# A change to a kernel

A Trainium2 kernel in raw Bass. Each change is traced through the code before it is run; then its result is given, and at the end why.

## The inputs

From the reference program:

~~~python
kernel_name = 'mk_prb_d2_jaxref_r8_0c3c84'
~~~

The reference program's inputs, by name, type and shape:

~~~text
L0_attn_x: float32 [8, 512, 128]
L0_attn_Q: float32 [64, 128, 16]
L0_attn_K: float32 [64, 128, 16]
L0_attn_V: float32 [64, 128, 16]
L0_attn_W: float32 [128, 64, 16]
L0_ffn_router_weight: float32 [32, 128]
L0_ffn_e_score_bias: float32 [32]
L0_ffn_gate_up_proj: float32 [32, 128, 128]
L0_ffn_down_proj: float32 [32, 128, 64]
L0_ffn_shared_gate_w: float32 [128, 128]
L0_ffn_shared_up_w: float32 [128, 128]
L0_ffn_shared_down_w: float32 [128, 128]
L1_attn_norm_w: float32 [128]
L1_attn_Wq: float32 [128, 128]
L1_attn_Wk: float32 [128, 64]
L1_attn_Wv: float32 [128, 64]
L1_attn_Wo: float32 [128, 128]
L1_attn_gate: float32 []
L1_attn_log_temperature: float32 []
L1_ffn_qweights: int32 [6, 128, 128]
L1_ffn_scales: float32 [6, 128, 8]
L1_ffn_biases: float32 [6, 128]
L1_ffn_lora_a: float32 [6, 32, 128]
L1_ffn_lora_b: float32 [6, 128, 32]
L1_ffn_ln_gamma: float32 [3, 128]
L1_ffn_ln_beta: float32 [3, 128]
~~~

## The kernel

This version passes the check below. Parts that the changes do not touch are left out, as marked.

~~~python
from contextlib import ExitStack
import concourse.bass as bass
from concourse import mybir
F32 = mybir.dt.float32
F32R = mybir.dt.float32r
BF16 = mybir.dt.bfloat16
I32 = mybir.dt.int32
U32 = mybir.dt.uint32
ACT = mybir.ActivationFunctionType
ALU = mybir.AluOpType
AX = mybir.AxisListType.X
P = 128
B, T, D = 8, 512, 128
TILES = T // P
# ... lines 15 to 18 left out
H1, KV1, HD1 = 4, 2, 32
QKV1 = (H1 + 2 * KV1) * HD1
# ... lines 21 to 32 left out
G = 4
ROUNDS0 = B * PAIRS
# ... lines 35 to 44 left out
RROWS = 3
# ... lines 46 to 56 left out
        self.eng, self.sem, self.base, self.n = eng, sem, base, 0
# ... lines 58 to 62 left out
def build(nc, a, out_dram):
    with ExitStack() as ctx:
        def sb(name, shape, dt=F32):
            return ctx.enter_context(nc.sbuf_tensor(name, shape, dt))
        def sem(name):
            return ctx.enter_context(nc.semaphore(name))
# ... lines 69 to 116 left out
        rinv1 = sb("rinv1", [P, H1 * TILES])
# ... lines 118 to 122 left out
        rrow = sb("rrow", [P, RROWS, T])
# ... lines 124 to 140 left out
        acc_cols = rrow[:, 2, :]
# ... lines 142 to 147 left out
        ss1 = sb("ss1", [P, G, TILES * (H1 + KV1)])
        rn1 = sb("rn1", [P, G, TILES * (H1 + KV1)])
# ... lines 150 to 162 left out
        flat_rrow = rrow[:, :, :].rearrange("p n t -> p (n t)")
# ... lines 164 to 178 left out
        QK = (H1 + KV1) * HD1
# ... lines 180 to 198 left out
        def qk_banks(n):
            if n < ROUNDS0 and n % PAIRS < 3:
                return [(bank[4], bank[5]), (bank[6], bank[5]), (bank[7], bank[6])][n % PAIRS]
            if n >= ROUNDS0 and (n - ROUNDS0) % G == 1:
                return bank[4], bank[5]
            return bank[6], bank[7]
        VALUE_BANKS = [6, 4, 5]
        VALUE_BANK_FIRST = [2, 3, 4, 5, 4, 7, 4, 7]
        def value_bank(b, f):
            return bank[VALUE_BANKS[f % 3]] if b else bank[VALUE_BANK_FIRST[f]]
        def logits_bank(b):
            return bank[5] if b else bank[7]
        def ffn_bank(g):
            return bank[4] if g == G - 1 else bank[g]
        def rows1_bank(g):
            return bank[3] if g == G - 1 else bank[7]
        LAST_Y_BANKS = [bank[6], bank[0]]
        LAST_ROWS_BANKS = [bank[1], bank[4]]
        LAST_SUMS_BANKS = [bank[5], bank[2]]
# ... lines 218 to 223 stand in the diff
        router_loaded = sem("router_loaded")
        ebias_loaded = sem("ebias_loaded")
        gu_loaded = sem("gu_loaded")
        lora_loaded = sem("lora_loaded")
        w1_loaded = sem("w1_loaded")
        w1_taken = sem("w1_taken")
        w_loaded = sem("w_loaded")
        ident_ready = sem("ident_ready")
        mask_ready = sem("mask_ready")
        pool_setup = sem("pool_setup")
        wqkv_hi_ready = sem("wqkv_hi_ready")
        wqkv_lo_ready = sem("wqkv_lo_ready")
        wqkv_rest_ready = sem("wqkv_rest_ready")
# ... lines 237 to 263 left out
        v_done = sem("v_done")
        v_taken = sem("v_taken")
        scored = sem("scored")
        max_ready = sem("max_ready")
        exp_done = sem("exp_done")
        rinv_ready = sem("rinv_ready")
        turned = sem("turned")
        pt_ready = sem("pt_ready")
        pt4_ready = sem("pt4_ready")
        scored1 = [sem(f"scored1_{c}") for c in range(NCH)]
        max1_ready = [sem(f"max1_ready{c}") for c in range(NCH)]
        exp1_done = [[sem(f"exp1_done{c}{h}") for h in range(2)] for c in range(NCH)]
        turned1 = [sem(f"turned1_{s}") for s in range(TURNS)]
# ... lines 277 to 282 stand in the diff
        rinv0_stored = sem("rinv0_stored")
        rrow0_loaded = [sem(f"rrow0_loaded{i}") for i in range(RROWS)]
        y_divided = sem("y_divided")
        w_out0_hi_ready = sem("w_out0_hi_ready")
        w_out0_lo_ready = sem("w_out0_lo_ready")
        w_out0_whole = sem("w_out0_whole")
        yt_hi_ready = sem("yt_hi_ready")
        yt_lo_ready = sem("yt_lo_ready")
        y_done = sem("y_done")
        y_ready = sem("y_ready")
        gu_done = sem("gu_done")
        silu_done = sem("silu_done")
        su_done = sem("su_done")
# ... lines 296 to 312 left out
        qkv1_ready = sem("qkv1_ready")
        ss1_ready = sem("ss1_ready")
        rn1_ready = sem("rn1_ready")
        qkn_ready = sem("qkn_ready")
        lin_done = sem("lin_done")
        var1_ready = sem("var1_ready")
        nmr_ready = sem("nmr_ready")
        zn_ready = sem("zn_ready")
        znt_done = sem("znt_done")
        gt_ready = sem("gt_ready")
        f_done = sem("f_done")
        h_ready = sem("h_ready")
        ffn_done = sem("ffn_done")
# ... lines 326 to 331 stand in the diff
        exp_count = max_count
        def score_bank(n, c):
            return SCORE_BANK[c]
        def score_bank1(k, c):
            if k % (2 * G) == 0:
                return [6, 0, 6][c]
            return 2 if k % (2 * G) == 1 and c == 0 else SCORE_BANK[c]
        def turn_count(n, s):
            return n * TURNS + s + 1
        def turned_rows1(k):
            return pt1 if k % 2 else pt
        block = ctx.enter_context(nc.Block())
        x_v = a["x"].rearrange("b (t p) d -> b p t d", p=P)
        out_v = out_dram.rearrange("b (t p) d -> b p t d", p=P)
        GROUPS = B // G
# ... lines 347 to 363 left out
        late_loads = [
            (down_raw[:, :, :], a["down"]), (w_out0[:, :, :], a["w_out0"]),
            (wqkv1[:, :], a["wqkv1"]), (norm_w[:, :], a["norm_w"]), (wo1[:, :], a["wo1"]),
            (gate1[:, :], a["gate1"].partition_broadcast(P)), (temp1[:, 0:1], a["temp1"].partition_broadcast(P)),
# ... lines 368 to 372 left out
        w1_loads = [(qw, a["qw"]), (bias_raw, a["bias_row"].partition_broadcast(P))]
        w1_loads += [(qs[g * GROUP:(g + 1) * GROUP, :, :], a["qs"][g, :, :].partition_broadcast(GROUP)) for g in range(D // GROUP)]
        W1_LOADS = 16 * len(w1_loads)
        @block.sync
        def _(sp):
            def load_x(b):
                sp.dma_start(x_all[:, b, :, :], x_v[b, :, :, :]).then_inc(x_loaded[b], 16)
            wqkv_v = a["wqkv"].rearrange("p (a b n) -> p a b n", a=3, n=P)
            half = TILES // 2
            sp.dma_start(x_all[:, 0, 0:half, :], x_v[0, :, 0:half, :]).then_inc(x_half_loaded, 16)
            sp.dma_start(x_all[:, 0, half:TILES, :], x_v[0, :, half:TILES, :]).then_inc(x_loaded[0], 16)
            for i, (ab, pairs) in enumerate(WQKV_PIECES):
                sp.dma_start(wqkv_raw[:, ab, pairs, :], wqkv_v[:, ab, pairs, :]).then_inc(wqkv_loaded[i], 16)
                if i == 1:
                    sp.dma_start(rw_raw, a["router"]).then_inc(router_loaded, 16)
            sp.dma_start(ebias[:, :], a["ebias"].partition_broadcast(P)).then_inc(ebias_loaded, 16)
            sp.dma_start(gu_raw[:, :, :], a["gu"]).then_inc(gu_loaded, 16)
            for dst, src in late_loads:
                sp.dma_start(dst, src).then_inc(w_loaded, 16)
            for b in range(1, B):
                load_x(b)
            def store_weights(b):
                sp.wait_ge(combt_ready, b + 1)
                sp.dma_start(weights[b, :, :].rearrange("e (t q) -> (e t) q", q=P), combt).then_inc(combt_stored, 16)
                sp.wait_ge(combt_stored, 16 * (b + 1))
            def spread_weights(b, u):
                m = b * (UNITS - 1) + u - 1
                if m >= CROWS:
                    sp.wait_ge(hm_ready, m - CROWS + 1)
                for h in range(2):
                    sp.dma_start(crow[h * I:(h + 1) * I, m % CROWS, :],
                                 weights[b, 2 * (u - 1) + h, :].partition_broadcast(I)).then_inc(crow_loaded[m % CROWS], 16)
            def store_sums(b):
                sp.wait_ge(rinv0_copied, b + 1)
                sp.dma_start(sums[b, :, :, :].rearrange("p h (t q) -> (p h t) q", q=P), rinv0_rows).then_inc(rinv0_stored, 16)
            def spread_sums0(b, p):
                n = b * PAIRS + p
                if n >= RROWS:
                    sp.wait_ge(y_divided, n - RROWS + 1)
                for h in range(2):
                    sp.dma_start(rrow[h * DQ:(h + 1) * DQ, n % RROWS, :], sums[b, p, h, :].partition_broadcast(DQ)).then_inc(rrow0_loaded[n % RROWS], 16)
            for b in range(B):
# ... lines 415 to 417 left out
                if b == B - 1:
                    for dst, src in lora_loads:
                        sp.dma_start(dst, src).then_inc(lora_loaded, 16)
                store_sums(b)
                spread_weights(b, 1 + CROWS)
                sp.wait_ge(rinv0_stored, 16 * (b + 1))
                for u in range(2, UNITS):
                    if u + CROWS < UNITS:
                        spread_weights(b, u + CROWS)
                    if u in SUMS_AFTER:
                        spread_sums0(b, SUMS_AFTER.index(u))
                if b == B - 2:
                    sp.wait_ge(hm_ready, (B - 1) * (UNITS - 1))
                    sp.wait_ge(y_divided, (B - 1) * PAIRS)
# ... lines 432 to 440 stand in the diff
                sp.dma_start(out_v[B - 1, :, t, :], x_all[:, B - 1, t, :]).then_inc(stored, 16)
            sp.wait_ge(stored, 16 * (B + 1))
        @block.gpsimd
        def _(pool):
            setup = Chain(pool, pool_setup, 0)
            pool.memset(mhalf[:, :], -0.5).then_inc(pool_setup, 1)
            setup.n += 1
            setup.step(pool.memset(ident[:, :], 0.0))
            pool.affine_select(out=ident[:, :], in_=ident[:, :], compare_op=ALU.not_equal, fill=1.0, base=0,
                               pattern=[[-1, P]], channel_multiplier=1).then_inc(ident_ready, 1)
            def inv_sqrt0(b):
                s = slice(b * TILES, (b + 1) * TILES)
                pool.wait_ge(var_ready, b + 2)
                pool.tensor_tensor(rstd[:, s], var[:, s], mhalf[:, s], ALU.pow).then_inc(rstd_ready, 1)
            def causal_pieces(later, hide, k):
                for h in range(P // k):
                    rows_h = slice(h * k, (h + 1) * k)
                    setup.step(pool.affine_select(out=later[rows_h, :, :], in_=later[rows_h, :, :], compare_op=ALU.is_ge, fill=1.0,
                                                  base=0, pattern=[[-k, P // k], [1, P]], channel_multiplier=-1))
                    setup.step(pool.affine_select(out=hide[rows_h, :], in_=hide[rows_h, :], compare_op=ALU.not_equal, fill=NEG,
                                                  base=0, pattern=[[-1, k]], channel_multiplier=1))
            setup.step(pool.memset(later0[:, :, :], 0.0))
            setup.step(pool.memset(hide0[:, :], 0.0))
            for half in range(2):
                s = slice(half * TILES // 2, (half + 1) * TILES // 2)
                pool.wait_ge(var_ready, half + 1)
                pool.tensor_tensor(rstd[:, s], var[:, s], mhalf[:, s], ALU.pow).then_inc(rstd_ready, 1)
            causal_pieces(later0, hide0, DQ)
# ... lines 469 to 476 stand in the diff
            def divide_pair(b, p):
                n = b * PAIRS + p
                pool.wait_ge(rrow0_loaded[n % RROWS], 32 * (n // RROWS + 1))
                pool.wait_ge(y_ready, n + 1)
                pool.tensor_tensor(yt[:, p, :], yt[:, p, :], rrow[:, n % RROWS, :], ALU.mult).then_inc(y_divided, 1)
            def low_part(b, u):
                pool.wait_ge(hi_ready, b * UNITS + u + 1)
                pool.tensor_tensor(hm_lo[u % 3], sg[u % 3], hm_hi[u % 3].bitcast(F32), ALU.subtract).then_inc(pool_lo_ready, 1)
            def units(b):
                for u in POOL_LO:
                    low_part(b, u)
                    for p in POOL_LO[u]:
                        divide_pair(b, p)
# ... lines 490 to 551 left out
            for b in range(B):
# ... lines 553 to 559 left out
                if b == B - 2:
                    join_w_out0()
                    pool.wait_ge(rinv_ready, (B - 1) * PAIRS + 2)
                    second_layer_weights()
            for q in range(GROUPS):
# ... lines 565 to 573 left out
                def inv_norms(g, half):
                    c = slice(half * TILES // 2 * (H1 + KV1), (half + 1) * TILES // 2 * (H1 + KV1))
                    pool.wait_ge(ss1_ready, n0 + g + 1)
                    pool.tensor_tensor(rn1[:, g, c], ss1[:, g, c], mhalf[:, 0:TILES // 2 * (H1 + KV1)], ALU.pow).then_inc(rn1_ready, 1)
                def norm_qk(g):
                    pool.wait_ge(rn1_ready, 2 * (n0 + g) + 2)
                    rn = rn1[:, g, :].rearrange("p (t h) -> p t h", t=TILES)
                    setup.step(pool.tensor_tensor(rn[:, :, 0:H1], rn[:, :, 0:H1], temp1[:, 1:2].unsqueeze(1).to_broadcast([P, TILES, H1]), ALU.mult))
                    qv = qkv1[g][:, :, 0:H1 * HD1].rearrange("p t (h d) -> p t h d", d=HD1)
                    kv = qkv1[g][:, :, H1 * HD1:QK].rearrange("p t (h d) -> p t h d", d=HD1)
                    pool.tensor_tensor(qv, qv, rn[:, :, 0:H1].unsqueeze(3).to_broadcast([P, TILES, H1, HD1]), ALU.mult)
                    kn_v = kn1[g].rearrange("p t (h r d) -> p t h r d", r=H1 // KV1, d=HD1)
                    for r in range(H1 // KV1):
                        last = pool.tensor_tensor(kn_v[:, :, :, r, :], kv,
                                                  rn[:, :, H1:H1 + KV1].unsqueeze(3).to_broadcast([P, TILES, KV1, HD1]), ALU.mult)
# ... lines 589 to 609 left out
                inv_sqrt(1, 1)
                norm_qk(0)
                inv_sqrt(1, 2)
                inv_sqrt(1, 3)
                inv_norms(1, 0)
                add_rows1(3)
                inv_sqrt(2, 0)
                inv_sqrt(2, 1)
                inv_sqrt(2, 2)
                inv_sqrt(2, 3)
                inv_norms(1, 1)
                norm_qk(1)
                for g in range(2, G):
                    inv_norms(g, 0)
# ... lines 624 to 634 stand in the diff
        def _(act):
            def load_table(func):
                act.activation(table_out[:, :], mhalf[:, 0:1], func)
            act.wait_ge(pool_setup, 1)
            load_table(ACT.Exp)
            def high_wqkv(i):
                ab, pairs = WQKV_PIECES[i]
                act.wait_ge(wqkv_loaded[i], 16)
                act.activation(wqkv_hi[:, ab, pairs, :], wqkv_raw[:, ab, pairs, :], ACT.Copy).then_inc(wqkv_hi_ready, 1)
            high_wqkv(0)
            for half in range(2):
                c = slice(half * T // 2, (half + 1) * T // 2)
                act.wait_ge(tr_done, half + 1)
                act.activation(xt_hi[:, 0, c], bank[4 + half][:, 0:T // 2], ACT.Copy).then_inc(xt_hi_ready, 1)
# ... lines 649 to 696 left out
            def exps1(k, c, h):
                act.wait_ge(max1_ready[c], k + 1)
                if k:
                    act.wait_ge(turned1[4 if c == 2 else 2 * c + h], k)
                if c == 0 and k >= 2:
                    act.wait_ge(rinv_ready, ROUNDS0 + k - 1)
                for t in CHUNKS[c]:
                    w, o, s = P * (t + 1), SCORE_COL[t], slice(h * TILES + t, h * TILES + t + 1)
                    last = act.activation(probs[:, h * HALF + PROB[t]:h * HALF + PROB[t] + w], bank[score_bank1(k, c) + h][:, o:o + w],
                                          ACT.Exp, bias=mneg[:, s], accum_out=rsum[:, k % 2, s])
                last.then_inc(exp1_done[c][h], 1)
            def take_tile1_1(k):
                act.wait_ge(turned1[4], k + 1)
                act.activation(turned_rows1(k)[:, :, 0:2, 1, :], turn_bank1(k, 4).rearrange("p (h j q) -> p h j q", h=2, q=P), ACT.Copy).then_inc(pt1_ready[4], 1)
            def take_turned1(k, s):
# ... lines 712 to 718 stand in the diff
                act.wait_ge(rinv0_turned, b + 1)
                act.activation(rinv0_rows, SUMS[0:PAIRS * 2 * TILES, 0:P], ACT.Copy).then_inc(rinv0_copied, 1)
            def copy_y(n):
                act.wait_ge(y_done, n + 1)
                act.activation(yt[:, n % PAIRS, :], bank[6], ACT.Copy).then_inc(y_ready, 1)
            def high_rows(b, p):
                act.wait_ge(y_divided, b * PAIRS + p + 1)
                act.activation(yt_hi[p], yt[:, p, :], ACT.Copy).then_inc(yt_hi_ready, 1)
            def high_part(n, u):
                if u:
                    act.wait_ge(hm_ready, n // UNITS * (UNITS - 1) + u)
                else:
                    act.wait_ge(su_done, n + 1)
# ... lines 732 to 745 left out
            def first_layer(b):
# ... lines 747 to 754 left out
                for p in range(PAIRS):
# ... lines 756 to 763 left out
                    elif b:
# ... lines 765 to 785 left out
                for u in range(UNITS):
# ... lines 787 to 789 left out
                    if b == B - 1:
                        if u in ROWS1_AFTER:
                            act.wait_ge(y_done, ROUNDS0)
# ... lines 793 to 832 left out
            for q in range(GROUPS):
# ... lines 834 to 878 left out
                round_q(ROUNDS0 + n0, 1.0)
# ... lines 880 to 883 left out
                round_k(ROUNDS0 + n0)
# ... lines 885 to 893 left out
                def copy_y1(g):
                    act.wait_ge(y_done, ROUNDS0 + n0 + g + 1)
# ... lines 896 to 898 left out
                round_q(ROUNDS0 + n0 + 1, 1.0)
                round_k(ROUNDS0 + n0 + 1)
                exps1(2 * n0, 1, 1)
                exps1(2 * n0, 1, 0)
                for g in range(G):
                    ka = 2 * (n0 + g)
                    kb = ka + 1
                    if g:
                        take_tile1_1(ka - 1)
                        if q == 0 and g > 1:
                            take_turned1(ka - 1, 2)
                        if g + 1 < G:
                            round_k(ROUNDS0 + n0 + g + 1)
                    if g:
                        exps1(ka, 1, 1)
                        exps1(ka, 1, 0)
                        exps1(ka, 2, 0)
                        exps1(ka, 2, 1)
                    exps1(kb, 0, 1)
                    exps1(kb, 0, 0)
                    if g == 0:
                        take_turned1(ka, 1)
                        take_turned1(ka, 2)
                        exps1(ka, 2, 0)
# ... lines 923 to 929 stand in the diff
                    exps1(kb, 1, 1)
                    if g == 0:
                        take_tile1_1(ka)
                    exps1(kb, 2, 0)
                    exps1(kb, 2, 1)
                    if g + 1 < G:
                        exps1(kb + 1, 0, 0)
                        exps1(kb + 1, 0, 1)
                    if g + 2 < G:
                        round_q(ROUNDS0 + n0 + g + 2, 1.0)
                take_tile1_1(2 * (n0 + G) - 1)
                if q + 1 < GROUPS:
                    load_table(ACT.Gelu)
                    take_ht(q + 1, 0)
                if q + 1 == GROUPS:
# ... lines 945 to 951 stand in the diff
                take_sums1(n0 + G - 1)
                if q + 1 < GROUPS:
                    take_ht(q + 1, 1)
        @block.vector
        def _(dve):
            chain = Chain(dve, dve_chain, 0)
            def stats0(b):
                dve.wait_ge(x_loaded[b], 16)
                for t in range(TILES):
                    last = dve.bn_stats(stats[:, b * TILES + t, :], x_all[:, b, t, :])
                chain.step(last)
            def variances0(b):
                s = slice(b * TILES, (b + 1) * TILES)
# ... lines 965 to 1062 left out
                    last = dve.tensor_reduce(mneg_h[:, :, t], psum[:, b:b + 2, o:o + P * (t + 1)], AX, ALU.max, negate=True)
                last.then_inc(max_ready, 1)
            def invert_sums(rnd):
                p = rnd % PAIRS
                dve.wait_ge(exp_done, rnd * NCH + NCH)
                dve.reciprocal(rinv0[:, p * 2 * TILES:(p + 1) * 2 * TILES], rsum[:, rnd % 2, :]).then_inc(rinv_ready, 1)
            def take_turned1(k, steps):
                for s in steps:
                    dve.wait_ge(turned1[s], k + 1)
                    dve.tensor_copy(turned_rows1(k)[:, s % 2, :, 3 - s // 2, :], turn_bank1(k, s).rearrange("p (j q) -> p j q", q=P)).then_inc(pt1_ready[s], 1)
            def row_maxima1(k, c):
                dve.wait_ge(scored1[c], k + 1)
                for t in CHUNKS[c]:
                    b, o = score_bank1(k, c), SCORE_COL[t]
# ... lines 1077 to 1084 stand in the diff
                dve.reciprocal(rinv1[:, k % 2 * 2 * TILES:(k % 2 + 1) * 2 * TILES], rsum[:, k % 2, :]).then_inc(rinv_ready, 1)
            def first_variances(half):
                s = slice(half * TILES // 2, (half + 1) * TILES // 2)
                dve.wait_ge(x_loaded[0] if half else x_half_loaded, 16)
                for t in range(TILES)[s]:
                    last = dve.bn_stats(stats[:, t, :], x_all[:, 0, t, :])
                chain.step(last)
                for t in range(TILES)[s]:
                    last = dve.bn_aggr(mv[:, t, :], stats[:, t, :])
                chain.step(last)
                dve.tensor_scalar(var[:, s], mv[:, s, 1], EPS, None, ALU.add).then_inc(var_ready, 1)
            for half in range(2):
                first_variances(half)
            first_norm_rows()
# ... lines 1099 to 1139 left out
            def first_layer(b):
# ... lines 1141 to 1162 left out
                for u in range(UNITS):
# ... lines 1164 to 1183 left out
                    elif u == LORA_AFTER:
# ... lines 1185 to 1214 left out
            for q in range(GROUPS):
# ... lines 1216 to 1219 left out
                def sum_squares(g):
                    chain.step(dve.tensor_reduce(ss1[:, g, :].rearrange("p (t h) -> p t h", t=TILES), sq1[g].rearrange("p t (h d) -> p t h d", d=HD1), AX, ALU.add))
# ... lines 1222 to 1253 left out
                rest_q(ROUNDS0 + n0, 1.0)
                stats1(q, 2, 1)
                add_hidden(1, 2)
                rest_k(ROUNDS0 + n0)
# ... lines 1258 to 1267 left out
                rest_q(ROUNDS0 + n0 + 1, 1.0)
                row_maxima1(2 * n0 + 1, 0)
                rest_k(ROUNDS0 + n0 + 1)
                def add_attention(g, n0=n0):
                    dve.wait_ge(rows_done, n0 + g + 1)
                    dve.tensor_tensor(x_all[:, n0 + g, :, :].rearrange("p t d -> p (t d)"), rows1_bank(g), xn1[g].rearrange("p t d -> p (t d)"),
                                      ALU.add).then_inc(rows_ready, 1)
                for g in range(G):
                    ka = 2 * (n0 + g)
                    kb = ka + 1
                    if g:
                        if q or g == 1:
                            take_turned1(ka - 1, [2])
                        if g + 1 < G:
                            rest_q(ROUNDS0 + n0 + g + 1, 1.0)
                        row_maxima1(ka, 1)
                    if g:
                        row_maxima1(ka, 2)
# ... lines 1286 to 1292 stand in the diff
                        take_ffn(G - 1)
                        row_maxima1(ka, 2)
                    row_maxima1(kb, 1)
                    if g == 0:
                        for h in range(2):
                            dve.wait_ge(exp1_done[2][h], ka + 1)
                    row_maxima1(kb, 2)
                    if g == 0:
                        invert_sums1(ka)
                    take_turned1(kb, [0])
                    if kb == 2 * B - 1:
                        take_turned1(kb, [1, 2])
                        invert_sums1(kb)
                        take_turned1(kb, [3])
# ... lines 1307 to 1310 left out
                    elif q + 1 < GROUPS:
                        dve.wait_ge(rows_ready, n0 + 1)
                        norm_rows1(n0 + G, 0)
                    if g:
                        add_attention(g - 1)
                    take_turned1(kb, [1])
                    invert_sums1(kb)
                    take_turned1(kb, [3])
                    if q == 0 and 0 < g < G - 1:
                        b = B - 3 + g
                        dve.wait_ge(x1_ready, b + 1)
                        row_stats(b, x_all[:, b, :, :], x1_var_ready)
                if q + 1 == GROUPS:
# ... lines 1324 to 1334 stand in the diff
                        dve.tensor_tensor(x[:, c], LAST_ROWS_BANKS[half][:, c], past[:, c], ALU.add).then_inc(rows_ready, 1)
                    break
                take_turned1(2 * (n0 + G) - 1, [2])
                dve.wait_ge(rows_ready, n0 + 2)
                norm_rows1(n0 + G, 1)
                if q + 1 < GROUPS:
                    dve.wait_ge(rows_ready, n0 + G - 1)
# ... lines 1342 to 1348 stand in the diff
                add_attention(G - 1)
                if q + 1 < GROUPS:
                    dve.wait_ge(rows_ready, n0 + G)
                    norm_rows1(n0 + G, G - 1)
                    stats1(q + 1, 0, 2)
        @block.tensor
        def _(pe):
            mm = nc.tensor.matmul
            K = dict(skip_group_check=True)
            def transpose_rows(dst, src):
                for t in range(TILES):
                    last = nc.tensor.transpose(dst[:, t * P:(t + 1) * P], src[:, t, :], ident[:, :])
                return last
# ... lines 1362 to 1366 left out
            def add_lora():
                pe.wait_ge(lora_loaded, 16 * len(lora_loads))
                pe.wait_ge(rinv0_copied, B)
                pe.wait_ge(y_ready, ROUNDS0)
# ... lines 1371 to 1380 left out
            def project_values(b, fills):
                for f in fills:
# ... lines 1383 to 1390 left out
                    elif f >= 3:
                        pe.wait_ge(v_taken, b * FILLS + f - 2)
                    elif f:
# ... lines 1394 to 1418 left out
            def product1(k, c, t, part):
# ... lines 1420 to 1423 left out
                for h in range(2):
                    r = slice((2 * (k % 2) + h) * HD1, (2 * (k % 2) + h + 1) * HD1)
# ... lines 1426 to 1438 left out
                return tile_products1(k, 1, 0)
            def masks1(k, c, first=False):
                return masks(score_bank1(k, c), c, first)
            def turn1(k, s):
                blocks(turn_bank1(k, s), s).then_inc(turned1[s], 1)
            def turn_blocks(rnd, s):
                blocks(turn_bank(rnd, s), s).then_inc(turned, 1)
            def blocks(dst, s):
                part = [(s % 2, 3, j) for j in range(4)] if s < 2 else [(s % 2, 2, j) for j in range(3)] + [(s % 2, 0, 0)]
                if s == 4:
                    part = [(h, 1, j) for h in range(2) for j in range(2)]
                for i, (h, t, j) in enumerate(part):
                    v = h * HALF + PROB[t] + j * P
# ... lines 1452 to 1458 stand in the diff
                pe.wait_ge(pt_ready, (b + 1) * PAIRS * (TURNS - 1))
                nc.tensor.transpose(SUMS[0:PAIRS * 2 * TILES, 0:P], rinv0[:, :], ident[:, :]).then_inc(rinv0_turned, 1)
            def weigh_values(Y, heads, m):
                for k in range(TILES):
                    first = max(k, 1)
                    for i, (rows_t, v) in enumerate(heads):
                        c = i * m
                        last = mm(Y[c:c + m, first * P:T], v(k), rows_t[:, k, first:TILES, :].rearrange("p t q -> p (t q)"),
                                  start=(k == 0), stop=(k == TILES - 1), tile_position=(0, c), **K)
                for i, (rows_t, v) in enumerate(heads):
                    c = i * m
                    last = mm(Y[c:c + m, 0:P], v(0), rows_t[:, 3, 2, :], start=False, stop=True, tile_position=(0, c), **K)
                last.then_inc(y_done, 1)
# ... lines 1472 to 1499 left out
            def project_last_out(i):
                pe.wait_ge(w_out0_whole, 1)
                pe.wait_ge(y_divided, (B - 1) * PAIRS + 2 * i + 2)
# ... lines 1503 to 1567 left out
            def slot(n):
# ... lines 1569 to 1577 left out
                elif b:
# ... lines 1579 to 1619 left out
            def units(b):
# ... lines 1621 to 1632 left out
                for u in range(2, UNITS):
# ... lines 1634 to 1645 left out
                    elif u == LORA_AFTER:
                        add_lora()
                    elif u in TURN1_AFTER:
# ... lines 1649 to 1704 left out
            for q in range(GROUPS):
                n0 = q * G
                def turn_q(g):
                    pe.wait_ge(qkn_ready, n0 + g + 1)
                    transpose_rows(qk_banks(ROUNDS0 + n0 + g)[0], qkv1[g][:, :, 0:H1 * HD1]).then_inc(qk_done, 1)
                def turn_k(g):
                    transpose_rows(qk_banks(ROUNDS0 + n0 + g)[1], kn1[g]).then_inc(qk_done, 1)
                def weigh_batch(g):
                    v1 = (H1 + KV1) * HD1
                    for s in range(TURNS):
                        pe.wait_ge(pt1_ready[s], 2 * (n0 + g) + 2)
                    weigh_values(bank[6],
                                 [((pt, pt1)[j][:, h, :, :, :], lambda k, c=v1 + j * HD1: qkv1[g][:, k, c:c + HD1]) for j in range(2) for h in range(2)], HD1)
                def weigh_tile(half, t, keys):
                    v1 = (H1 + KV1) * HD1
                    for k in keys:
                        for i in range(H1):
                            c = v1 + i // 2 * HD1
                            rows_t = (pt, pt1)[i // 2][:, i % 2, :, :, :]
                            last = mm(LAST_Y_BANKS[half][i * HD1:(i + 1) * HD1, t * P:(t + 1) * P], qkv1[G - 1][:, k, c:c + HD1],
                                      rows_t[:, k, t, :] if t else rows_t[:, 3, 2, :], start=(k == 0), stop=(k == t), tile_position=(0, i * HD1), **K)
                    return last
                def project_qkv(g):
                    pe.wait_ge(ht_ready[g], q + 1)
                    if g:
                        pe.wait_ge(qkv1_ready, n0 + g)
                    elif q == 0:
                        pe.wait_ge(acc_copied, B)
                    else:
                        pe.wait_ge(y_divided, ROUNDS0 + n0)
                        pe.wait_ge(rows_ready, n0 - 1)
                    o = psum[:, 6:8, :].rearrange("p b n -> p (b n)")
                    for t in range(TILES):
                        last = mm(o[:, t * QKV1:(t + 1) * QKV1], ht[g][:, t * P:(t + 1) * P], wqkv1[:, :], start=True, stop=True)
                    last.then_inc(qkv1_done, 1)
                def turn_norm(k, g):
                    if g > 1:
                        pe.wait_ge(gt_ready, (q * BLOCKS + k) * G + g - 1)
# ... lines 1743 to 1749 stand in the diff
                    last.then_inc(znt_done, 1)
                def lin_out(k, g):
                    pe.wait_ge(gt_ready, (q * BLOCKS + k) * G + g + 1)
                    mm(bank[g], lin[:, 2 * k + 1, :], gt[g], start=True, stop=True).then_inc(f_done, 1)
                def last_out(g, half):
                    pe.wait_ge(gt_ready, (q * BLOCKS + BLOCKS - 1) * G + g + 1)
                    if half == 0:
                        mm(ffn_bank(g), bias_on[0:96, :], bias_bf[0:96, NLIN - 1, :].unsqueeze(1).to_broadcast([96, TILES, D]), start=True, stop=False, **K)
                    for t in range(half * TILES // 2, (half + 1) * TILES // 2):
                        c = slice(t * P, (t + 1) * P)
                        mm(ffn_bank(g)[:, c], ht[g][:, c], ident[:, :], is_transpose=True, start=False, stop=False, **K)
                        last = mm(ffn_bank(g)[:, c], gt[g][:, c], lin[:, NLIN - 1, :], start=False, stop=True, **K)
                    if half:
# ... lines 1763 to 1793 left out
                turn_norm(1, 1)
                pe.wait_ge(qkv1_ready, n0 + G)
                turn_q(0)
                if q == 0:
                    turn_acc(B - 1)
                lin_in(q, 2, 0)
                lin_out(1, 1)
                turn_norm(1, 2)
                if q == 0:
                    pe.wait_ge(x1_ready, B)
                turn_k(0)
                lin_in(q, 2, 1)
                turn_norm(1, 3)
# ... lines 1807 to 1813 stand in the diff
                        last = mm(rows1_bank(g)[:, c], y1t[g][:, c], wo1[:, :], start=True, stop=True)
                    last.then_inc(rows_done, 1)
                def last_rows(half):
                    pe.wait_ge(y_divided, ROUNDS0 + B + half)
                    lo, hi = LAST_TILES[half]
                    for t in range(lo, hi):
                        c = slice(t * P, (t + 1) * P)
                        last = mm(LAST_ROWS_BANKS[half][:, c], y1t[G - 1][:, c], wo1[:, :], start=True, stop=True)
                    last.then_inc(rows_done, 1)
                def finish(k):
                    turn1(k, 1)
                    pe.wait_ge(pt1_ready[4], k)
                    output_rows(G - 2)
                    pe.wait_ge(exp1_done[1][0], k + 1)
                    turn1(k, 2)
                    pe.wait_ge(pt1_ready[0], k + 1)
                    pe.wait_ge(pt1_ready[1], k + 1)
                    weigh_tile(0, 3, range(0, 2))
                    pe.wait_ge(exp1_done[1][1], k + 1)
                    turn1(k, 3)
                    for h in range(2):
                        pe.wait_ge(exp1_done[2][h], k + 1)
                    turn1(k, 4)
                    weigh_tile(0, 3, range(2, 4))
                    pe.wait_ge(pt1_ready[2], k + 1)
# ... lines 1839 to 1845 stand in the diff
                    last.then_inc(sums_turned, 1)
                    pe.wait_ge(pt1_ready[4], k + 1)
                    weigh_tile(1, 1, range(2)).then_inc(y_done, 1)
                    last_rows(0)
                    last_rows(1)
                lin_in(q, 2, 2)
                lin_in(q, 2, 3)
                turn_norm(2, 0)
                turn_norm(2, 1)
                pe.wait_ge(qk_lo_ready, (ROUNDS0 + n0) * 2 + 2)
                tile_products1(2 * n0, 0, 3)
                masks1(2 * n0, 0).then_inc(scored1[0], 1)
                last_out(0, 0)
# ... lines 1859 to 1873 left out
                def first_pair(k):
# ... lines 1875 to 1881 left out
                    pe.wait_ge(qk_lo_ready, (ROUNDS0 + n0 + 1) * 2 + 1)
# ... lines 1883 to 1892 left out
                def even_pair(k, g):
# ... lines 1894 to 1903 left out
                    masks1(k + 1, 0).then_inc(scored1[0], 1)
                    if g + 1 < G:
                        pe.wait_ge(qk_lo_ready, (ROUNDS0 + n0 + g + 1) * 2 + 1)
                    weigh_batch(g - 1)
                    pe.wait_ge(exp1_done[1][1], k + 1)
                    turn1(k, 1)
                    if g + 1 < G:
                        pe.wait_ge(qk_lo_ready, (ROUNDS0 + n0 + g + 1) * 2 + 2)
                    else:
                        pe.wait_ge(rows_ready, n0 + g - 1)
                    turn1(k, 3)
                    pe.wait_ge(exp1_done[1][0], k + 1)
                    turn1(k, 0)
# ... lines 1917 to 1923 stand in the diff
                        pe.wait_ge(pt1_ready[1], k)
                    else:
                        for h in range(2):
                            pe.wait_ge(exp1_done[0][h], k + 1)
                    masks1(k, 1, True)
                    if g + 1 < G:
                        pe.wait_ge(qk_lo_ready, (ROUNDS0 + n0 + g + 1) * 2 + 2)
                        if g:
                            for h in range(2):
                                pe.wait_ge(exp1_done[0][h], k + 1)
                        else:
                            pe.wait_ge(pt1_ready[2], k)
                            pe.wait_ge(pt1_ready[3], k)
                        products_beside(k).then_inc(scored1[1], 1)
                    else:
                        tile_products1(k, 1, 2)
                        tile_products1(k, 1, 0).then_inc(scored1[1], 1)
                    if g:
# ... lines 1942 to 1948 stand in the diff
                    tile_products1(k, 2, 1)
                    masks1(k, 2).then_inc(scored1[2], 1)
                    if g + 1 < G:
                        masks1(k + 1, 0).then_inc(scored1[0], 1)
                    if g:
                        pe.wait_ge(y_ready, copied1(n0 + g - 1))
                    else:
                        for h in range(2):
                            pe.wait_ge(exp1_done[2][h], k)
                        turn1(k - 1, 4)
                    for h in range(2):
                        pe.wait_ge(exp1_done[0][h], k + 1)
                    turn1(k, 0)
# ... lines 1962 to 1991 left out
                if q + 1 < GROUPS:
                    turn_rows(q + 1, 0)
                if q + 1 == GROUPS:
                    break
                pe.wait_ge(pt1_ready[4], 2 * (n0 + G))
                turn_sums1(n0 + G - 1)
# ... lines 1998 to 2004 left out
def kernel(**inputs):
# ... lines 2006 to 2041 left out
    for name, v in lay.items():
        v = _np.ascontiguousarray(v)
        arrays[f"in_{name}"] = v
        args[name] = nc.dram_tensor(f"in_{name}", v.shape, _mybir.dt.from_np(v.dtype), kind="ExternalInput").ap()
    out = nc.dram_tensor("out_rows", (B, T, D), F32, kind="ExternalOutput").ap()
# ... lines 2047 to 2049 left out
~~~

## The check

Each version is built for the chip and then run in the instruction-level simulator with its race detector on. The run must end, and the outputs must be finite and agree with the reference within bounds. A version can fail by a data race, a semaphore race, a deadlock, NaN or inf, wrong values, a read of memory that it has not written, or a refusal by the build. The simulator fills memory that was never written with NaN and refuses most reads of bytes that still belong to an earlier tile.

## Change 1, to the kernel above

~~~diff
--- before.py
+++ after.py
@@ -218,6 +218,8 @@
         LAST_TILES = [(2, 4), (0, 2)]
         def copied1(n):
             return ROUNDS0 + n - n // G
+        def spread1(n):
+            return n - n // G + 1
         x_loaded = [sem(f"x_loaded{i}") for i in range(B)]
         x_half_loaded = sem("x_half_loaded")
         wqkv_loaded = [sem(f"wqkv_loaded{i}") for i in range(4)]
@@ -277,6 +279,8 @@
         pt1_ready = [sem(f"pt1_ready{s}") for s in range(TURNS)]
         spread_ready = sem("spread_ready")
         sums_turned = sem("sums_turned")
+        rinv1_stored = sem("rinv1_stored")
+        rrow1_loaded = sem("rrow1_loaded")
         rrow_ready = sem("rrow_ready")
         rinv0_turned = sem("rinv0_turned")
         rinv0_copied = sem("rinv0_copied")
@@ -326,6 +330,7 @@
         ffn_ready = sem("ffn_ready")
         stored = sem("stored")
         sums = nc.dram_tensor("sums", (B, PAIRS, 2, TILES * P), F32).ap()
+        sums1 = nc.dram_tensor("sums1", (B, H1 * TILES, P), F32).ap()
         weights = nc.dram_tensor("weights", (B, E, TILES * P), F32).ap()
         def max_count(n, c):
             return n * NCH + c + 1
@@ -432,9 +437,20 @@
                     for dst, src in w1_loads:
                         sp.dma_start(dst, src).then_inc(w1_loaded, 16)
                     sp.wait_ge(wf_ready, 1)
+            def spread_sums1(n):
+                sp.wait_ge(rinv_ready, ROUNDS0 + 2 * n + 2)
+                sp.dma_start(sums1[n, :, :].rearrange("r q -> q r"), rinv1[:, :], allow_slow_non_contiguous=True).then_inc(rinv1_stored, 16)
+                sp.wait_ge(y_divided, ROUNDS0 + n)
+                sp.wait_ge(rinv1_stored, 16 * spread1(n))
+                for h in range(H1):
+                    sp.dma_start(rrow[h * HD1:(h + 1) * HD1, 0, :], sums1[n, h * TILES:(h + 1) * TILES, :].rearrange("t q -> (t q)").partition_broadcast(HD1)).then_inc(rrow1_loaded, 16)
             for b in range(B - 1):
+                if b % G == 0:
+                    spread_sums1(b)
                 sp.wait_ge(rows_ready, b + 1)
                 sp.dma_start(out_v[b, :, :, :], x_all[:, b, :, :]).then_inc(stored, 16)
+                if b % G < G - 2:
+                    spread_sums1(b + 1)
             for half in range(2):
                 t = slice(*LAST_TILES[half])
                 sp.wait_ge(rows_ready, B + half)
@@ -469,8 +485,8 @@
             pool.memset(corr[:, :, E:E + 2], GONE).then_inc(mask_ready, 1)
             def spread_sums1(n):
                 pool.wait_ge(rinv_ready, ROUNDS0 + 2 * n + 2)
-                if n:
-                    pool.wait_ge(sums_turned, n)
+                if n // G:
+                    pool.wait_ge(sums_turned, n // G)
                 heads = rinv1[:, :].rearrange("p (h t) -> p t h", h=H1)
                 pool.tensor_copy(spread[:, :, :].rearrange("p t (h m) -> p t h m", h=H1),
                                  heads.unsqueeze(3).to_broadcast([P, TILES, H1, HD1])).then_inc(spread_ready, 1)
@@ -624,11 +640,12 @@
                     inv_norms(g, 1)
                     norm_qk(g)
                 for g in range(G):
-                    spread_sums1(n0 + g)
+                    if g == G - 1:
+                        spread_sums1(n0 + g)
                     if q == 0 and 0 < g < G - 1:
                         inv_sqrt1(B - 3 + g)
                     if g < G - 1:
-                        pool.wait_ge(rrow_ready, n0 + g + 1)
+                        pool.wait_ge(rrow1_loaded, 16 * H1 * spread1(n0 + g))
                         pool.wait_ge(y_ready, copied1(n0 + g + 1))
                         pool.tensor_tensor(y1t[g], y1t[g], rrow[:, 0, :], ALU.mult).then_inc(y_divided, 1)
         @block.scalar
@@ -712,7 +729,7 @@
                 act.wait_ge(turned1[s], k + 1)
                 act.activation(turned_rows1(k)[:, s % 2, :, 3 - s // 2, :], turn_bank1(k, s).rearrange("p (j q) -> p j q", q=P), ACT.Copy).then_inc(pt1_ready[s], 1)
             def take_sums1(n):
-                act.wait_ge(sums_turned, n + 1)
+                act.wait_ge(sums_turned, n // G + 1)
                 act.wait_ge(y_divided, ROUNDS0 + n)
                 act.activation(rrow[:, 0, :], SUMS, ACT.Copy).then_inc(rrow_ready, 1)
             def take_sums0(b):
@@ -923,7 +940,7 @@
                         exps1(ka, 2, 1)
                     if g:
                         copy_y1(g - 1)
-                        take_sums1(n0 + g - 1)
+                        take_turned1(ka, 2)
                     if g:
                         take_tile1_1(ka)
                     exps1(kb, 1, 0)
@@ -945,7 +962,7 @@
                     first, second = (slice(lo * P, hi * P) for lo, hi in LAST_TILES)
                     act.wait_ge(y_done, ROUNDS0 + B)
                     act.activation(y1t[G - 1][:, first], LAST_Y_BANKS[0][:, first], ACT.Copy).then_inc(y_ready, 1)
-                    act.wait_ge(sums_turned, B)
+                    act.wait_ge(sums_turned, GROUPS)
                     act.wait_ge(y_divided, ROUNDS0 + B - 1)
                     act.activation(rrow[:, 0, second], LAST_SUMS_BANKS[1][:, second], ACT.Copy).then_inc(rrow_ready, 1)
                     break
@@ -1077,8 +1094,10 @@
                     last = dve.tensor_reduce(mneg_h[:, :, t], psum[:, b:b + 2, o:o + P * (t + 1)], AX, ALU.max, negate=True)
                 last.then_inc(max1_ready[c], 1)
             def invert_sums1(k):
-                if k % 2 == 0 and k:
-                    dve.wait_ge(spread_ready, k // 2)
+                if k % (2 * G) == 0 and k:
+                    dve.wait_ge(spread_ready, k // (2 * G))
+                elif k % 2 == 0 and k:
+                    dve.wait_ge(rinv1_stored, 16 * spread1(k // 2 - 1))
                 for c in range(NCH):
                     for h in range(2):
                         dve.wait_ge(exp1_done[c][h], k + 1)
@@ -1286,7 +1305,7 @@
                         if g + 1 < G:
                             rest_k(ROUNDS0 + n0 + g + 1)
                         row_maxima1(kb, 0)
-                        take_turned1(ka, [1, 0, 2, 3])
+                        take_turned1(ka, [1, 0, 3])
                         invert_sums1(ka)
                     else:
                         take_turned1(ka, [0, 3])
@@ -1324,11 +1343,11 @@
                     x, past = (v.rearrange("p t d -> p (t d)") for v in (x_all[:, B - 1, :, :], xn1[G - 1]))
                     cols = [slice(lo * P, hi * P) for lo, hi in LAST_TILES]
                     y = y1t[G - 1]
-                    dve.wait_ge(sums_turned, B)
+                    dve.wait_ge(sums_turned, GROUPS)
                     dve.wait_ge(y_ready, copied1(B) + 1)
                     dve.tensor_tensor(y[:, cols[0]], y[:, cols[0]], LAST_SUMS_BANKS[0][:, cols[0]], ALU.mult).then_inc(y_divided, 1)
                     dve.wait_ge(y_done, ROUNDS0 + B + 1)
-                    dve.wait_ge(rrow_ready, B)
+                    dve.wait_ge(rrow_ready, GROUPS)
                     dve.tensor_tensor(y[:, cols[1]], LAST_Y_BANKS[1][:, cols[1]], rrow[:, 0, cols[1]], ALU.mult).then_inc(y_divided, 1)
                     for half, c in enumerate(cols):
                         dve.wait_ge(rows_done, n0 + G + half)
@@ -1342,7 +1361,7 @@
                     norm_rows1(n0 + G, G - 2)
                     stats1(q + 1, 0, 0)
                 dve.wait_ge(y_done, ROUNDS0 + n0 + G)
-                dve.wait_ge(rrow_ready, n0 + G)
+                dve.wait_ge(rrow_ready, q + 1)
                 dve.tensor_tensor(y1t[G - 1], bank[6], rrow[:, 0, :], ALU.mult).then_inc(y_divided, 1)
                 if q + 1 < GROUPS:
                     stats1(q + 1, 0, 1)
@@ -1452,7 +1471,7 @@
                     last = nc.tensor.transpose(dst[:, i * P:(i + 1) * P], probs[:, v:v + P], ident[:, :])
                 return last
             def turn_sums1(n):
-                pe.wait_ge(spread_ready, n + 1)
+                pe.wait_ge(spread_ready, n // G + 1)
                 transpose_rows(SUMS, spread).then_inc(sums_turned, 1)
             def turn_sums0(b):
                 pe.wait_ge(rinv_ready, (b + 1) * PAIRS)
@@ -1743,7 +1762,7 @@
                     elif k:
                         pe.wait_ge(gt_ready, (q * BLOCKS + k - 1) * G + g + 3)
                     elif q and g:
-                        pe.wait_ge(rrow_ready, n0)
+                        pe.wait_ge(rrow_ready, q)
                     for t in range(TILES):
                         pe.wait_ge(zn_ready, ((q * BLOCKS + k) * G + g) * TILES + t + 1)
                         last = nc.tensor.transpose(bank[4 + g % 2][:, t * P:(t + 1) * P], zn[g][:, t, :], ident[:, :])
@@ -1807,7 +1826,6 @@
                 lin_out(1, 2)
                 lin_out(1, 3)
                 def output_rows(g, n0=n0):
-                    pe.wait_ge(rrow_ready, n0 + g + 1)
                     pe.wait_ge(y_divided, ROUNDS0 + n0 + g + 1)
                     for t in range(TILES):
                         c = slice(t * P, (t + 1) * P)
@@ -1839,7 +1857,7 @@
                     pe.wait_ge(pt1_ready[3], k + 1)
                     weigh_tile(0, 2, range(3)).then_inc(y_done, 1)
                     weigh_tile(1, 0, range(1))
-                    pe.wait_ge(spread_ready, B)
+                    pe.wait_ge(spread_ready, GROUPS)
                     for half, (lo, hi) in enumerate(LAST_TILES):
                         for t in range(lo, hi):
                             last = nc.tensor.transpose(LAST_SUMS_BANKS[half][:, t * P:(t + 1) * P], spread[:, t, :], ident[:, :])
@@ -1917,7 +1935,6 @@
                     for h in range(2):
                         pe.wait_ge(exp1_done[2][h], k + 1)
                     turn1(k, 2)
-                    turn_sums1(n0 + g - 1)
                 def odd_pair(k, g):
                     if g:
                         pe.wait_ge(pt1_ready[0], k)
@@ -1942,7 +1959,6 @@
                         pe.wait_ge(pt1_ready[3], k)
                         turn1(k - 1, 4)
                         pe.wait_ge(pt1_ready[2], k)
-                        pe.wait_ge(rrow_ready, n0 + g)
                     else:
                         pe.wait_ge(qk_lo_ready, (ROUNDS0 + n0 + 1) * 2 + 2)
                         pe.wait_ge(ffn_ready, n0 + G)
~~~

### Trace

1. The hunks in order.
 - `spread1(n)` is added, with semaphores `rinv1_stored` and `rrow1_loaded` and DRAM tensor `sums1` (8, 16, 128).
 - SP gains a `spread_sums1(n)`: `rinv1` to `sums1[n]`, then four broadcasts into `rrow[:, 0, :]`, run for n = 0, 1, 2, 4, 5, 6.
 - Pool keeps its spread only for g == G-1 and waits on `rrow1_loaded` elsewhere.
 - ACT drops `take_sums1` inside the pairs and takes turn 2 of `ka` for g >= 1, so DVE drops that turn.
 - `invert_sums1` gets a new guard.
 - Counts of `sums_turned`, `spread_ready` and `rrow_ready` become per group.
 - PE loses `turn_sums1` in `even_pair` and two `rrow_ready` waits.

2. `n - n // G + 1` gives 1, 2, 3 for n = 0, 1, 2 and 4, 5, 6, 7 for n = 4, 5, 6, 7. SP's trips: b=0 spreads 0 and then 1; b=1 spreads 2; b=2 and b=3 none; b=4 spreads 4 and 5; b=5 spreads 6; b=6 none. That is six calls with targets 16 to 96 on `rinv1_stored`, and 64 to 384 on `rrow1_loaded`. Pool's `16 * H1 * spread1(n0 + g)` asks 64, 128, 192, 256, 320, 384. The counts agree.

3. Is the layout right? `rinv1` is [128, 16] with column `k % 2 * 8 + h * 4 + t`, so head 2*(k%2)+h at columns 4*head+t. The store through `"r q -> q r"` puts column r, partition q at `sums1[n, r, q]`. The load gives `rrow[32h + d, 0, 128t + q]` the value `sums1[4h + t, q]`, shape [32, 512] on both sides. `weigh_batch` orders heads j then h at rows 32*(2j+h), and the old route, `"p (h t) -> p t h"` with transposes per t, gave the same cell. The values match.

4. Is the store a legal DMA? SBUF to DRAM on SP, no cast, single-element runs. 2048 elements over 16 engines is about 128 descriptors each, far below the 65,535 the Trainium skill's DMA page gives. `allow_slow_non_contiguous=True` is a builder keyword whose handling is not printed; its name fits the 4-byte runs. Nothing printed shows a refusal.

5. Can `rinv1` be overwritten while the DMA reads it? `invert_sums1(k)` for k=2, 4, 6 waits `rinv1_stored` 16, 32, 48; k=8 waits `spread_ready` 1, since n=3 is read by Pool; k=10, 12, 14 wait 64, 80, 96. Odd k follows even k on DVE. SP starts only at `rinv_ready` ROUNDS0+2n+2, so both halves are present, and the next inversion cannot begin before the store's full count. Each 16 belongs to one DMA in flight, so the count is not filled by a later one. Closed.

6. Can `rrow[:, 0, :]` be overwritten early? SP waits `y_divided` ROUNDS0+n before loading n. For n=0 that is all of layer one's divisions, whose last reader of slot 0 is included. For n=1 and 2 it is Pool's previous multiply. For n=4 it is ROUNDS0+4, the DVE multiply of n=3, which followed ACT's `take_sums1(3)` through `rrow_ready` 1. ACT's own writes wait ROUNDS0+3 and ROUNDS0+7, after Pool's reads of n=2 and n=6. The four broadcasts share a semaphore, but Pool waits the whole 64 and the next four start only after Pool's multiply, so no partial fill is mistaken. Closed.

7. Does SP's order deadlock? Invert 4 (g=2) needs spread 1's store, which needs `rows_ready` 1. `add_attention(0)` runs in DVE's g=1 trip, before invert 4. It needs `y_divided` ROUNDS0+1, from Pool after spread 0 and `copy_y1(0)`; spread 0 needs only inverts 0 and 1. Invert 6 needs spread 2, after `rows_ready` 2 from the g=2 trip. Group two: spread 4 needs `rows_ready` 4, produced at the end of DVE's q=0, before invert 10. Invert 14 needs spread 6, after `rows_ready` 6, from g=2. No cycle. SP waits only for issue of its output stores until the final `16 * (B + 1)`, and there are 9 such stores.

8. Group counts. `spread_ready` rises at n=3 and 7; PE waits n//G+1 = 1 and later GROUPS = 2. `sums_turned` rises in `turn_sums1(3)` and `finish`: 1 and 2. Pool for n=7 waits `sums_turned` 1 before rewriting `spread`. `rrow_ready` rises at `take_sums1(3)` and ACT's last copy; DVE waits 1 and GROUPS, and `turn_norm` waits q=1. Uses in unprinted lines cannot be checked.

9. Turn 2 moves to ACT. Increments of `pt1_ready[2]` for k=0..7: ACT, DVE, ACT, ACT, ACT, ACT, ACT, DVE; in group two ACT and DVE alternate. Can two engines' increments swap? `turn1(ka, 2)` follows `weigh_batch(g - 1)`, which waits `pt1_ready[s]` >= ka, and `odd_pair` waits `pt1_ready[2]` >= k. Each take waits `turned1[2]` >= k+1, so the increments are strictly ordered. The same `weigh_batch` completes its reads of `pt` before that turn lands, so ACT's write to `pt` is ordered.

10. Does the new ACT position hang? ACT has already run `exps1(ka, 2, *)`, which `turn1(ka, 2)` needs, and `take_tile1_1(ka)` comes after. PE in `odd_pair` issues `turn1(k - 1, 4)` before waiting `pt1_ready[2]`, and ACT's take of 2 does not need turn 4. No cycle.

11. Do the removed PE waits expose a bank? In `odd_pair`, `rrow_ready` showed ACT past `take_sums1`, a read of `SUMS`. No such read now occurs there, and `pt1_ready[2]` >= k comes from ACT at the same place, after `copy_y1`. DVE's progress is carried by `pt1_ready[3]`. In `output_rows` the `y_divided` wait follows `y_ready`, hence `copy_y1(g)`; for g=3 it follows `rrow_ready` too. `turn_sums1(3)` waits `spread_ready` 1, which follows invert 7 and so all exps of k=7. The bank name of `SUMS` is not printed, but its remaining writes have these orders.

12. Is `y_divided` still single-valued at each wait? n=4's increment needs SP's load after ROUNDS0+4. DVE's for n=7 follows `sums_turned` 2, hence Pool's spread of 7, issued after its multiply of 6, as before. Ordered.

13. Weighing: no printed line leaves a fault. The riskiest access is SP's write of `rrow[:, 0, :]`, closed by `sp.wait_ge(y_divided, ROUNDS0 + n)`; next is the reuse of `rinv1`, closed by the `rinv1_stored` wait. The remaining doubt is the store's keyword and unprinted users of the recounted semaphores. The forecast is a pass.

Verdict before the run: it passes the check (chance of passing: 80 in 100).

### Result

The version passed the check.

## Why change 1 passed

A near version was refused by the build:

~~~text
ValueError: Your last dimension for sums1 ap.ap=[[1, 128], [128, 16]] isn't contiguous! This results in O(n) DMAs for 1 element each. Fix or silence with `dma_start(..., allow_slow_non_contiguous=True)` or `with nc.allow_non_contiguous_dma(reason=...)`, which add [1, 1] padding
  line 2063, in kernel: build(nc, args, out)
  line 381, in build: @block.sync
  line 449, in _: spread_sums1(b)
  line 442, in spread_sums1: sp.dma_start(sums1[n, :, :].rearrange("r q -> q r"), rinv1[:, :]).then_inc(rinv1_stored, 16)
~~~

From that version to this one:

~~~diff
--- before.py
+++ after.py
@@ -440,5 +440,5 @@
             def spread_sums1(n):
                 sp.wait_ge(rinv_ready, ROUNDS0 + 2 * n + 2)
-                sp.dma_start(sums1[n, :, :].rearrange("r q -> q r"), rinv1[:, :]).then_inc(rinv1_stored, 16)
+                sp.dma_start(sums1[n, :, :].rearrange("r q -> q r"), rinv1[:, :], allow_slow_non_contiguous=True).then_inc(rinv1_stored, 16)
                 sp.wait_ge(y_divided, ROUNDS0 + n)
                 sp.wait_ge(rinv1_stored, 16 * spread1(n))
~~~

The place where it could most easily have broken is the new store: `sums1[n, :, :].rearrange("r q -> q r")` makes the last dimension of the DRAM side step 128 elements, so every run is one element. The near version lacked only `allow_slow_non_contiguous=True`, and the builder refused it: "Your last dimension for sums1 ap.ap=[[1, 128], [128, 16]] isn't contiguous!". The deciding rule is the builder's and comes from the message, which also names the keyword as a way to silence it. The Trainium skill's DMA page agrees on the cost: a non-contiguous last dim lowers to one descriptor per element. That is slow but legal: 128 x 16 = 2048 runs, far under the 65,535 per engine.

Once built, the DRAM round trip needs, among others, three orders. `sp.wait_ge(rinv1_stored, 16 * spread1(n))` holds the loads until the store has landed. `dve.wait_ge(rinv1_stored, 16 * spread1(k // 2 - 1))` keeps `rinv1` whole until it is stored. `sp.wait_ge(y_divided, ROUNDS0 + n)` keeps `rrow[:, 0, :]` from being overwritten before the previous multiply has read it. No run of a version without these waits is shown.

On a chip. No chip run of this version is shown, and a pass in the simulator leaves that open.

The trace in hindsight. The forecast was right. Steps 4 to 6 decided it: step 4 met the refusal risk and step 5 and 6 closed both reuses. One step is false in part. Step 11 says that in `output_rows` the `y_divided` wait follows `y_ready`, hence `copy_y1(g)`, and that for g=3 it follows `rrow_ready` "too"; for g=3 the increment comes from the DVE multiply that reads `bank[6]` directly after waits on `y_done` and `rrow_ready`, and `copied1` counts no copy for that batch. The order holds all the same, because that multiply is itself the reader of `bank[6]`. Step 4 leaned on the keyword's name; the near version's message settles that doubt. Steps 8 and 11 rested partly on left-out lines, such as the definition of `SUMS` and other users of the recounted semaphores; the pass settles these for the simulator only.

To carry over. When a result is rerouted through DRAM with a transposing access pattern, check that the builder's contiguity check is answered, and that waits cover the store before the load, the source's reuse and the destination's last reader.
